# A change to a kernel

A Trainium2 kernel in raw Bass. Each change is traced through the code before it is run; then its result is given, and at the end why.

## The inputs

From the reference program:

~~~python
kernel_name = 'mk_gnn_preln_d2_gnn_r64_61bb0b'
~~~

The reference program's inputs, by name, type and shape:

~~~text
x: float32 [10000, 512]
src: int32 [15000]
dst: int32 [15000]
L0_gnn_W_l: float32 [3, 512, 512]
L0_gnn_W_r: float32 [3, 512, 512]
L0_gnn_b: float32 [3, 512]
L0_gnn_ln_g: float32 [3, 512]
L0_gnn_ln_b: float32 [3, 512]
L1_gnn_Ws_self: float32 [3, 512, 512]
L1_gnn_Ws_neigh: float32 [3, 512, 512]
L1_gnn_bs: float32 [3, 512]
~~~

## The kernel

This version passes the check below. Parts that the changes do not touch are left out, as marked.

~~~python
import concourse.bass as bass
from concourse import mybir
from contextlib import ExitStack
F32 = mybir.dt.float32
F32R = mybir.dt.float32r
BF16 = mybir.dt.bfloat16
I32 = mybir.dt.int32
ALU = mybir.AluOpType
ACT = mybir.ActivationFunctionType
AX = mybir.AxisListType
ds = bass.ds
P = 128
LN_EPS = 1e-5
def build_gnn(nc, x, src, dst, W_l, W_r, b0, ln_g, ln_b, Ws_self, Ws_neigh, b1, out):
    N, D = x.shape
    E = src.shape[0]
    KC = D // P
    LA, LB = W_l.shape[0], Ws_self.shape[0]
    L = LA + LB
    QUAD = 4
    NQ = -(-N // (QUAD * P))
    NT = NQ * QUAD
    NP = NT * P
    EP = max(p for p in range(1, P + 1) if E % p == 0)
    EC = E // EP
    CB = max(b for b in range(1, 7) if EC % (2 * b) == 0)
    LG = 8
    EK = -(-E // (P * LG)) * LG
    UNIT = 2 * P
    CH = 2 * (NT + E // UNIT + 1)
    FAR = 1 << 20
    node_tab = nc.dram_tensor("node_tab", (NP, 2), F32, kind="Internal").ap()
    comp_tab = nc.dram_tensor("comp_tab", (P * EK, 2), I32, kind="Internal").ap()
    edge_tab = nc.dram_tensor("edge_tab", (P * CH, 4), F32, kind="Internal").ap()
    H = [nc.dram_tensor(f"h{l}", (NP, D), F32, kind="Internal").ap() for l in range(L)]
    x1_dram = nc.dram_tensor("x1", (NP, D), F32, kind="Internal").ap()
    wp = [nc.dram_tensor(f"wp{l}", (P, 4, KC * D), F32, kind="Internal").ap() for l in range(L)]
    ctx = ExitStack()
    with ctx:
        def sb(name, shape, dt):
            return ctx.enter_context(nc.sbuf_tensor(name, shape, dt))
        def sem(name):
            return ctx.enter_context(nc.semaphore(name))
        banks = [ctx.enter_context(nc.psum_tensor(f"bank{i}", [P, 512], F32)) for i in range(8)]
# ... lines 45 to 59 left out
        bias = sb("bias", [P, L, D], F32)
        gain = sb("gain", [P, LA, D], F32)
        shift = sb("shift", [P, LA, D], F32)
        bsum = sb("bsum", [P, LA], F32)
        G = sb("G", [P, QUAD, 2, D], F32)
# ... lines 65 to 68 left out
        OUT = sb("OUT", [P, QUAD, D], F32)
        wtmp, wcen = OUT[:, 0:2, :], OUT[:, 2:4, :]
        W = sb("W", [P, 4, KC, D], F32R)
# ... lines 72 to 85 left out
        Y = sb("Y", [P, QUAD, D], F32)
# ... lines 87 to 93 left out
        HB, T1, T2, SQ = work[:, 0:2, :], work[:, 2, :], work[:, 3, :], work[:, 4, :]
# ... lines 95 to 122 left out
        X = sb("X", [P, QUAD, KC, P], F32)
        XR = sb("XR", [P, QUAD, D], F32)
        xhi = sb("xhi", [P, 2, KC, P], F32R)
        xlo = sb("xlo", [P, 2, KC, P], F32R)
        vhi = sb("vhi", [P, KC, P], F32R)
        vlo = sb("vlo", [P, KC, P], F32R)
        stat = sb("stat", [P, 2, 4], F32)
# ... lines 130 to 132 left out
        ymvb = sb("ymvb", [P, 6], F32)
        ymv = sb("ymv", [P, 2, 2], F32)
        ystat = sb("ystat", [P, 2, 4], F32)
        row_in = [X[:, :, :, :].rearrange("p q c k -> p q (c k)"), XR[:, :, :]]
        row_out = G[:, :, :, :].rearrange("p (b a) c d -> p b (a c) d", b=2)
        S = sb("S", [P, QUAD, 2, P], F32R)
        ghi = sb("ghi", [P, 2, D], F32R)
        glo = sb("glo", [P, 2, D], F32R)
        V = sb("V", [P, D], F32)
        XG = sb("XG", [P, 2, D], F32)
        XS = sb("XS", [P, 2, P], F32)
# ... lines 144 to 208 left out
        y_staged = sem("y_staged")
        y_loaded = [sem(f"y_loaded{j}") for j in range(QUAD)]
        x1_ready = sem("x1_ready")
        x1_stored = [sem(f"x1_stored{j}") for j in range(QUAD)]
        y_link = sem("y_link")
        y_stats = sem("y_stats")
        y_std = sem("y_std")
        y_norm = sem("y_norm")
        x_loaded = [sem(f"x_loaded{j}") for j in range(QUAD)]
        x1_loaded = [sem(f"x1_loaded{j}") for j in range(QUAD)]
# ... lines 219 to 222 left out
        xr_ready = sem("xr_ready")
        h_ready = sem("h_ready")
        hb_ready = sem("hb_ready")
        sq_ready = sem("sq_ready")
        std_ready = sem("std_ready")
        ln_chain = sem("ln_chain")
        out_ready = sem("out_ready")
# ... lines 230 to 237 left out
        vhi_ready = sem("vhi_ready")
        vlo_ready = sem("vlo_ready")
# ... lines 240 to 244 left out
        fin_stored = [sem(f"fin_stored{j}") for j in range(QUAD)]
        waits_passed = {e: sem(f"waits_passed_{e}") for e in ("SP", "Pool", "DVE")}
        H_CREDIT = QUAD
        OUT_CREDIT = QUAD
        HB_CREDIT = 2
        S_CREDIT = QUAD
        G_CREDIT = QUAD
        psT = [banks[0], banks[1]]
        psH = [banks[2], banks[3]]
        psV, psVT = banks[4], banks[5]
        block = ctx.enter_context(nc.Block())
        def wait_alone(eng, name, value):
            eng.wait_ge(name, value)
            eng.sem_inc(waits_passed[eng.engine.name], 1)
        def within(value, low, high):
            return nc.s_assert_within(value, low, high,
                                      skip_runtime_bounds_check_because="the tables and loops keep it there")
        def heavy_quads(eng, qh, nh):
            with eng.Fori(0, nh) as h:
                yield within(qh + h, 0, NQ - 1), h
        def quad_before(q):
            return within(q - 1, 0, NQ - 2)
        def first_heavy(eng):
            return (eng.value_load(scal_i[0:1, 0:1], min_val=0, max_val=NQ - 1),
                    eng.value_load(scal_i[0:1, 5:6], min_val=1, max_val=NQ))
        @block.sync
        def _(sp):
# ... lines 272 to 303 left out
            def load_tile(l, q, j):
                n = (l * NQ + q) * QUAD + j
                wait_alone(sp, h_ready, n + 1)
                if l < LA:
                    if not (l == 0 and isinstance(q, int) and q == 0):
                        wait_alone(sp, xr_ready, n + 1 - QUAD)
                sp.dma_start(X[:, j, :, :], H[l][ds((QUAD * q + j) * P, P), :]
                             .rearrange("p (c k) -> p c k", c=KC)).then_inc(x_loaded[j], 16)
            def load_x1(q, j):
                wait_alone(sp, out_ready, ((L - 1) * NQ + q) * QUAD + j + 1)
                sp.dma_start(XR[:, j, :], x1_dram[ds((QUAD * q + j) * P, P), :]).then_inc(x1_loaded[j], 16)
            def store_tile(l, q, j):
                n = (l * NQ + q) * QUAD + j
                wait_alone(sp, out_ready, n + 1 + OUT_CREDIT)
                sp.dma_start(H[l + 1][ds((QUAD * q + j) * P, P), :], OUT[:, j, :]).then_inc(out_stored[j], 16)
            def store_x1(q, j):
                wait_alone(sp, x1_ready, QUAD * q + j + 1)
                sp.dma_start(x1_dram[ds((QUAD * q + j) * P, P), :], Y[:, j, :]).then_inc(x1_stored[j], 16)
            for l in range(L):
                if l:
                    sp.wait_ge(h_ready, l * NT + H_CREDIT)
                sp.dma_start(W[:, 0:2, :, :].bitcast(F32).rearrange("p m c n -> p m (c n)"), wp[l][:, 0:2, :]).then_inc(W_loaded[0], 16)
                sp.dma_start(W[:, 2:4, :, :].bitcast(F32).rearrange("p m c n -> p m (c n)"), wp[l][:, 2:4, :]).then_inc(W_loaded[1], 16)
# ... lines 327 to 333 left out
                with sp.Fori(0, NQ - 1) as q:
                    for j in range(QUAD):
# ... lines 336 to 338 left out
                        if l == LA - 1:
                            store_x1(q, j)
                        if l < L - 1:
                            store_tile(l, q, j)
                if l < L - 1:
                    for j in range(QUAD):
                        if l == LA - 1:
                            store_x1(NQ - 1, j)
                        store_tile(l, NQ - 1, j)
                if l == LA - 1:
                    for j in range(QUAD):
                        sp.wait_ge(x1_stored[j], 16 * NQ)
        @block.gpsimd
        def _(pool):
# ... lines 353 to 436 left out
            def gather_neighbours(l, q, h, j):
                t = QUAD * q + j
                hn = QUAD * (l * nh + h) + j
                unit = pool.value_load(unit_i[0:1, 0, ds(t, 1)], min_val=0, max_val=CH // 2 - 1)
                more = pool.value_load(unit_i[0:1, 1, ds(t, 1)], min_val=0, max_val=E // UNIT)
                extra = pool.value_load(unit_i[0:1, 2, ds(t, 1)], min_val=0, max_val=CH // 2)
                wait_alone(pool, glo_ready, hn + 1)
                wait_alone(pool, g_summed, hn + 1)
                nc.gpsimd.tensor_copy(stage_i[:, j, :], edge_row[:, ds(2 * unit, 2)]).then_inc(g_staged, 1)
                nc.gpsimd.tensor_copy(stage_f[:, j, :].rearrange("p (a t) -> p a t", a=2),
                                      edge_dw[:, ds(2 * unit, 2), :]).then_inc(g_staged, 1)
                wait_alone(pool, g_staged, 2 * hn + 2)
                for c in range(2):
                    pool.indirect_dma_start(
                        out=G[:, j, c, :], out_offset=None, in_=H[l],
                        in_offset=bass.IndirectOffsetOnAxis(ap=stage_i[:, j, c:c + 1], axis=0)).then_inc(g_loaded[j], 16)
                for c in range(2):
                    last = nc.gpsimd.tensor_scalar(S[:, j, c, :], iota[:, 0:P], stage_f[:, j, 2 * c:2 * c + 1],
                                                   None, ALU.is_equal)
                last.then_inc(s_built, 1)
                with pool.If(more > 0):
                    with pool.Fori(0, more) as k:
                        e = l * extra_all + extra + k
                        u = within(unit + k + 1, 1, CH // 2 - 1)
                        wait_alone(pool, xg_used, e + 1)
                        nc.gpsimd.tensor_copy(xstage_i[:, :], edge_row[:, ds(2 * u, 2)]).then_inc(xg_staged, 1)
                        nc.gpsimd.tensor_copy(xstage_f[:, :].rearrange("p (a t) -> p a t", a=2),
                                              edge_dw[:, ds(2 * u, 2), :]).then_inc(xg_staged, 1)
                        wait_alone(pool, xg_staged, 2 * e + 2)
                        for c in range(2):
                            pool.indirect_dma_start(
                                out=XG[:, c, :], out_offset=None, in_=H[l],
                                in_offset=bass.IndirectOffsetOnAxis(ap=xstage_i[:, c:c + 1], axis=0)).then_inc(xg_loaded, 16)
                        nc.gpsimd.tensor_scalar(XS[:, 0, :], iota[:, 0:P], xstage_f[:, 0:1],
                                                xstage_f[:, 1:2], ALU.is_equal, ALU.mult)
                        nc.gpsimd.tensor_scalar(XS[:, 1, :], iota[:, 0:P], xstage_f[:, 2:3],
                                                xstage_f[:, 3:4], ALU.is_equal, ALU.mult).then_inc(xs_built, 1)
            def gather_x_again(q, j):
                n = QUAD * q + j
                wait_alone(pool, out_ready, (LA - 1) * NT + n + 1)
                with pool.If(q > 0):
                    wait_alone(pool, x1_stored[j], 16 * q)
                nc.gpsimd.tensor_copy(astage[:, j:j + 1], pos_read_i[:, ds(n, 1)]).then_inc(y_staged, 1)
                wait_alone(pool, y_staged, n + 1)
                pool.indirect_dma_start(
                    out=Y[:, j, :], out_offset=None, in_=x,
                    in_offset=bass.IndirectOffsetOnAxis(ap=astage[:, j:j + 1], axis=0)).then_inc(y_loaded[j], 16)
            pool.sem_inc(fin_staged, QUAD)
            def scatter_out(q, j):
                n = QUAD * q + j
                if not isinstance(q, int):
                    n = within(n, 0, NT - 1)
                wait_alone(pool, out_ready, (L - 1) * NT + n + 1 + OUT_CREDIT)
                nc.gpsimd.tensor_copy(astage[:, j:j + 1], pos_node_i[:, ds(n, 1)]).then_inc(fin_staged, 1)
                wait_alone(pool, fin_staged, n + 1 + QUAD)
                pool.indirect_dma_start(
                    out=out, out_offset=bass.IndirectOffsetOnAxis(ap=astage[:, j:j + 1], axis=0),
                    in_=OUT[:, j, :], in_offset=None, bounds_check=N - 1, oob_is_err=False).then_inc(fin_stored[j], 16)
            for l in range(L):
# ... lines 496 to 501 left out
                if l < L - 1:
                    if l == LA - 1:
                        with pool.If(qh > 0):
                            with pool.Fori(0, qh) as q:
                                for j in range(QUAD):
                                    gather_x_again(q, j)
                    for q, h in heavy_quads(pool, qh, nh):
                        for j in range(QUAD):
                            gather_neighbours(l, q, h, j)
                            if l == LA - 1:
                                gather_x_again(q, j)
# ... lines 513 to 581 left out
            def turn(l, q, j):
                n = (l * NQ + q) * QUAD + j
                pe.wait_ge(x_loaded[j], 16 * (l * NQ + q) + 16)
                pe.wait_ge(xlo_ready, n + 1)
                for c in range(KC):
                    last = nc.tensor.transpose(psT[j % 2][:, c * P:(c + 1) * P], X[:, j, c, :], ident[:, :])
                last.then_inc(xt_ready, 1)
# ... lines 589 to 608 left out
            def turn_v(l, h, j):
                pe.wait_ge(v_ready, QUAD * (l * nh + h) + j + 1)
                for c in range(KC):
                    last = nc.tensor.transpose(psVT[:, c * P:(c + 1) * P], V[:, c * P:(c + 1) * P], ident[:, :])
                last.then_inc(v_turned, 1)
            def products(h, hi, lo, w, chunks, first, final):
                last = None
                for c in chunks:
                    mm(h, hi[:, c, :], W[:, w, c, :], start=first and c == 0, stop=False, skip_group_check=True)
                    mm(h, hi[:, c, :], W[:, w + 1, c, :], start=False, stop=False, skip_group_check=True)
                    last = mm(h, lo[:, c, :], W[:, w, c, :], start=False, stop=final and c == KC - 1,
                              skip_group_check=True)
                return last
            def tile(l, q, j):
                n = (l * NQ + q) * QUAD + j
                if j < QUAD - 1:
                    turn(l, q, j + 1)
                else:
                    with pe.If(q < NQ - 1):
                        turn(l, within(q + 1, 1, NQ - 1), 0)
                pe.wait_ge(xlo_ready, n + 1 + 2)
                pe.wait_ge(hb_ready, n + 1)
                products(psH[j % 2][:, :], xhi[:, j % 2], xlo[:, j % 2], 0, range(KC), True, True).then_inc(h_ready, 1)
# ... lines 632 to 669 left out
        def _(act):
# ... lines 671 to 689 left out
            def normalise(i, b, free):
                s = 2 * i + b
                act.wait_ge(a_stats, s + 1)
                nc.scalar.activation(ms[:, b, 0, :], mv[:, b, :, 1], ACT.Sqrt, bias=eps[:, 0:1]).then_inc(a_std, 1)
                act.wait_ge(a_norm, s + 1)
                for j in range(QUAD):
                    if free:
                        act.wait_ge(a_stored[QUAD * b + j], 16 * i)
                    nc.scalar.activation(row_out[:, b, j, :], row_in[b][:, j, :], ACT.Relu, bias=ms[:, b, 2, j:j + 1],
                                         scale=ms[:, b, 1, j:j + 1]).then_inc(a_out, 1)
# ... lines 700 to 707 left out
            for j in range(QUAD):
                act.sem_inc(out_stored[j], 16)
            def split(l, q, j):
                n = (l * NQ + q) * QUAD + j
                act.wait_ge(xt_ready, n + 1)
                act.wait_ge(h_ready, n + 1 + H_CREDIT - 2)
                nc.scalar.copy(xhi[:, j % 2, :, :].rearrange("p c k -> p (c k)"), psT[j % 2][:, :]).then_inc(xhi_ready, 1)
                if l < LA:
                    act.wait_ge(out_ready, n + 1)
                    nc.scalar.copy(XR[:, j, :], X[:, j, :, :].rearrange("p c k -> p (c k)")).then_inc(xr_ready, 1)
            def weigh(l, q, h, j):
                hq = l * nh + h
                act.wait_ge(g_loaded[j], 32 * hq + 32)
                act.wait_ge(s_built, QUAD * hq + j + 1)
                act.wait_ge(g_summed, QUAD * hq + j + S_CREDIT)
                for c in range(2):
                    nc.scalar.activation(ghi[:, c, :], G[:, j, c, :], ACT.Copy,
                                         scale=stage_f[:, j, 2 * c + 1:2 * c + 2]).then_inc(ghi_ready, 1)
            def normalise_x1(q, j, m):
                act.wait_ge(y_norm, m + 1 + 2)
                act.wait_ge(out_stored[j], 16 * ((LA - 1) * NQ + q) + 16)
                nc.scalar.activation(OUT[:, j, :], Y[:, j, :], ACT.Relu, bias=ystat[:, j % 2, 2:3],
                                     scale=ystat[:, j % 2, 1:2]).then_inc(out_ready, 1)
            def x1_root(l, q, j, n):
                act.wait_ge(y_stats, n - (LA - 1) * NT + 1)
                nc.scalar.activation(ystat[:, j % 2, 0:1], ymv[:, j % 2, 1:2], ACT.Sqrt,
                                     bias=eps[:, 0:1]).then_inc(y_std, 1)
            def back(l, q, j, n):
                act.wait_ge(hb_ready, n + 1 + HB_CREDIT)
                if l < LA:
                    nc.scalar.activation(SQ, HB[:, j % 2, :], ACT.Square,
                                         accum_out=stat[:, j % 2, 0:1]).then_inc(sq_ready, 1)
                    act.wait_ge(sq_ready, n + 1)
                    nc.scalar.activation(stat[:, j % 2, 1:2], stat[:, j % 2, 0:1], ACT.Sqrt,
                                         bias=eps[:, 0:1], scale=1.0 / D).then_inc(std_ready, 1)
                elif l < L - 1:
                    act.wait_ge(out_stored[j], 16 * (l * NQ + q) + 16)
                    nc.scalar.activation(OUT[:, j, :], HB[:, j % 2, :], ACT.Relu).then_inc(out_ready, 1)
            def split_next(l, q, j):
                if j < QUAD - 1:
                    split(l, q, j + 1)
                else:
                    with act.If(q < NQ - 1):
                        split(l, within(q + 1, 1, NQ - 1), 0)
            def before(l, q, j, do):
                if j:
                    do(l, q, j - 1, (l * NQ + q) * QUAD + j - 1)
                else:
                    with act.If(q > 0):
                        do(l, quad_before(q), QUAD - 1, (l * NQ + q) * QUAD - 1)
            def tile(l, q, j, h=None):
                if h is None:
                    split_next(l, q, j)
                else:
                    act.wait_ge(v_turned, QUAD * (l * nh + h) + j + 1)
                    nc.scalar.copy(vhi[:, :, :].rearrange("p c k -> p (c k)"), psVT[:, :]).then_inc(vhi_ready, 1)
                    if j < QUAD - 1:
                        weigh(l, q, h, j + 1)
                    else:
                        with act.If(q < NQ - 1):
                            weigh(l, within(q + 1, 1, NQ - 1), h + 1, 0)
                if l < L - 1:
                    before(l, q, j, back)
                if h is not None:
                    split_next(l, q, j)
                if l == LA - 1:
                    if j >= 2:
                        normalise_x1(q, j - 2, QUAD * q + j - 2)
                    else:
                        with act.If(q > 0):
                            normalise_x1(quad_before(q), QUAD + j - 2, QUAD * q + j - 2)
                    before(l, q, j, x1_root)
            for l in range(L):
                split(l, 0, 0)
# ... lines 782 to 789 left out
                if l == LA - 1:
                    normalise_x1(NQ - 1, QUAD - 2, NT - 2)
                if l < L - 1:
                    back(l, NQ - 1, QUAD - 1, (l + 1) * NT - 1)
                if l == LA - 1:
                    x1_root(l, NQ - 1, QUAD - 1, (l + 1) * NT - 1)
                    normalise_x1(NQ - 1, QUAD - 1, NT - 1)
        @block.vector
        def _(dve):
            v = nc.vector
            chain = [0]
            def link(ins):
                chain[0] += 1
                ins.then_inc(dve_chain, 1)
                dve.wait_ge(dve_chain, chain[0])
            def bc_in(ap, n):
                return ap.unsqueeze(2).broadcast_to([ap.shape[0], ap.shape[1], n])
            def bc_out(ap, n):
                return ap.unsqueeze(1).broadcast_to([ap.shape[0], n, ap.shape[1]])
# ... lines 809 to 846 left out
            def count_step(i, b, static):
                if not static:
                    dve.wait_ge(cnt_used, i - 1)
                cols = ds(i * CB, CB)
                v.tensor_tensor(oh_hi[:, b, :, :], bc_out(iota_b[0:EP, 0:NT], CB), bc_in(dhi_b[:, cols], NT), ALU.is_equal)
                v.tensor_tensor(oh_lo[:, b, :, 0, :], bc_out(iota_b[0:EP, :], CB), bc_in(dlo_b[:, cols], P),
                                ALU.is_equal).then_inc(cnt_link, 1)
                dve.wait_ge(cnt_link, i + 1)
                v.tensor_tensor(oh_lo[:, b, :, 1, :], oh_lo[:, b, :, 0, :], bc_in(self_b[:, cols], P),
                                ALU.mult).then_inc(cnt_built, 1)
# ... lines 857 to 986 left out
            def in_buckets(k):
                b = within(k + qh0, 0, NQ - 1)
                v.tensor_tensor(bk_eq[:, :, :], bc_in(iota[:, ds(QUAD * b, QUAD)], EK), bc_out(c_bk, QUAD),
                                ALU.is_equal).then_inc(buck_link, 1)
                return ds(QUAD * b, QUAD), ds(QUAD * b, 1)
# ... lines 992 to 1016 left out
            def in_buckets_again(k):
                b = within(k + qh0, 0, NQ - 1)
                v.tensor_tensor(bk_eq[:, :, :], bc_in(iota[:, ds(QUAD * b, QUAD)], EK), bc_out(c_bk, QUAD),
                                ALU.is_equal).then_inc(buck2_link, 1)
                return ds(QUAD * b, QUAD), ds(QUAD * b, 1)
# ... lines 1022 to 1061 left out
            dve.sem_inc(y_link, 3)
            dve.sem_inc(y_norm, 2)
            dve.sem_inc(glo_ready, G_CREDIT)
            dve.sem_inc(ln_chain, 3)
            def split(l, q, j):
                n = (l * NQ + q) * QUAD + j
                dve.wait_ge(xhi_ready, n + 1)
                v.tensor_tensor(xlo[:, j % 2, :, :].rearrange("p c k -> p (c k)"), psT[j % 2][:, :],
                                xhi[:, j % 2, :, :].bitcast(F32).rearrange("p c k -> p (c k)"),
                                ALU.subtract).then_inc(xlo_ready, 1)
            def scale_shift(l, q, j, n):
                dve.wait_ge(std_ready, n + 1)
                v.reciprocal(stat[:, j % 2, 2:3], stat[:, j % 2, 1:2]).then_inc(ln_chain, 1)
                dve.wait_ge(ln_chain, 3 * n + 4)
                v.scalar_tensor_tensor(T1, HB[:, j % 2, :], stat[:, j % 2, 2:3], gain[:, l, :],
                                       ALU.mult, ALU.mult).then_inc(ln_chain, 1)
                dve.wait_ge(ln_chain, 3 * n + 5)
                v.tensor_tensor(T2, T1, shift[:, l, :], ALU.add).then_inc(ln_chain, 1)
            def residual(l, q, j, n):
                dve.wait_ge(ln_chain, 3 * n + 6)
                dve.wait_ge(xr_ready, n + 1)
                if l < LA - 1:
                    dve.wait_ge(out_stored[j], 16 * (l * NQ + q) + 16)
                    v.scalar_tensor_tensor(OUT[:, j, :], T2, 0.0, XR[:, j, :], ALU.max, ALU.add).then_inc(out_ready, 1)
                    return
                m = n - (LA - 1) * NT
                v.scalar_tensor_tensor(T1, T2, 0.0, XR[:, j, :], ALU.max, ALU.add).then_inc(y_link, 1)
                dve.wait_ge(y_link, 3 * m + 4)
                wait_alone(dve, y_loaded[j], 16 * q + 16)
                v.tensor_tensor(Y[:, j, :], Y[:, j, :], T1, ALU.add).then_inc(x1_ready, 1)
                dve.wait_ge(x1_ready, m + 1)
                v.bn_stats(ymvb[:, :], Y[:, j, :]).then_inc(y_link, 1)
                wait_alone(dve, y_link, 3 * m + 5)
                v.bn_aggr(ymv[:, j % 2, :], ymvb[:, :]).then_inc(y_stats, 1)
            def weigh(l, h, j):
                for c in range(2):
                    dve.wait_ge(ghi_ready, 2 * (QUAD * (l * nh + h) + j) + c + 1)
                    last = v.scalar_tensor_tensor(glo[:, c, :], G[:, j, c, :], stage_f[:, j, 2 * c + 1:2 * c + 2],
                                                  ghi[:, c, :].bitcast(F32), ALU.mult, ALU.subtract)
                last.then_inc(glo_ready, 1)
            def complete(l, q, h, j):
                dve.wait_ge(g_summed, QUAD * (l * nh + h) + j + 1 + S_CREDIT)
                dve.wait_ge(x_loaded[j], 16 * (l * NQ + q) + 16)
                v.scalar_tensor_tensor(V[:, :], X[:, j, :, :].rearrange("p c k -> p (c k)"), own[:, ds(QUAD * q + j, 1)],
                                       psV[:, :], ALU.mult, ALU.add).then_inc(v_ready, 1)
            def back(l, q, j, n):
                scale_shift(l, q, j, n)
                residual(l, q, j, n)
            def x1_scale(j, m):
                dve.wait_ge(y_std, m + 1)
                v.reciprocal(ystat[:, j % 2, 1:2], ystat[:, j % 2, 0:1]).then_inc(y_link, 1)
                dve.wait_ge(y_link, 3 * m + 6)
                v.scalar_tensor_tensor(ystat[:, j % 2, 2:3], ymv[:, j % 2, 0:1], -1.0, ystat[:, j % 2, 1:2],
                                       ALU.mult, ALU.mult).then_inc(y_norm, 1)
            def split_next(l, q, j):
                if j < QUAD - 1:
                    split(l, q, j + 1)
                else:
                    with dve.If(q < NQ - 1):
                        split(l, within(q + 1, 1, NQ - 1), 0)
            def before(l, q, j, do):
                if l < LA:
                    if j:
                        do(l, q, j - 1, (l * NQ + q) * QUAD + j - 1)
                    else:
                        with dve.If(q > 0):
                            do(l, quad_before(q), QUAD - 1, (l * NQ + q) * QUAD - 1)
            def tile(l, q, j, h=None):
                n = (l * NQ + q) * QUAD + j
                if h is None:
                    split_next(l, q, j)
                    before(l, q, j, back)
                else:
                    dve.wait_ge(vhi_ready, QUAD * (l * nh + h) + j + 1)
                    v.tensor_tensor(vlo[:, :, :].rearrange("p c k -> p (c k)"), psVT[:, :],
                                    vhi[:, :, :].bitcast(F32).rearrange("p c k -> p (c k)"),
                                    ALU.subtract).then_inc(vlo_ready, 1)
                    if j < QUAD - 1:
                        weigh(l, h, j + 1)
                    else:
                        with dve.If(q < NQ - 1):
                            weigh(l, h + 1, 0)
                    before(l, q, j, scale_shift)
                    split_next(l, q, j)
                    before(l, q, j, residual)
                if h is not None:
                    if j < QUAD - 1:
                        complete(l, q, h, j + 1)
                    else:
                        with dve.If(q < NQ - 1):
                            complete(l, within(q + 1, 1, NQ - 1), h + 1, 0)
                dve.wait_ge(h_ready, n + 1 + H_CREDIT)
                if LA <= l < L - 1:
                    if l > LA or j >= 2:
                        dve.wait_ge(out_ready, n + 1 + OUT_CREDIT - 2)
                    else:
                        dve.wait_ge(out_ready, n + 1 + OUT_CREDIT - 2)
                v.tensor_tensor(HB[:, j % 2, :], psH[j % 2][:, :], bias[:, l, :], ALU.add).then_inc(hb_ready, 1)
                if l == LA - 1:
                    if j:
                        x1_scale(j - 1, QUAD * q + j - 1)
                    else:
                        with dve.If(q > 0):
                            x1_scale(QUAD - 1, QUAD * q - 1)
                if l == L - 1:
                    dve.wait_ge(hb_ready, n + 1 + HB_CREDIT)
                    wait_alone(dve, x1_loaded[j], 16 * q + 16)
                    with dve.If(q > 0):
                        wait_alone(dve, fin_stored[j], 16 * q)
                    v.tensor_tensor(OUT[:, j, :], HB[:, j % 2, :], XR[:, j, :], ALU.add).then_inc(out_ready, 1)
            for l in range(L):
# ... lines 1173 to 1185 left out
                if l < LA:
                    back(l, NQ - 1, QUAD - 1, (l + 1) * NT - 1)
                if l == LA - 1:
                    x1_scale(QUAD - 1, NT - 1)
_INS = ["x", "src", "dst", "L0_gnn_W_l", "L0_gnn_W_r", "L0_gnn_b", "L0_gnn_ln_g", "L0_gnn_ln_b",
        "L1_gnn_Ws_self", "L1_gnn_Ws_neigh", "L1_gnn_bs"]
def kernel(**inputs):
    import numpy as _np
    import concourse.bacc as _bacc
    from concourse import mybir as _mybir
    from concourse.bass_utils import run_bass_kernel_spmd as _run
    nc = _bacc.Bacc("TRN2", target_bir_lowering=False, num_devices=1)
    arrays, args = {}, []
    for name in _INS:
        a = _np.ascontiguousarray(inputs[name])
        arrays[f"in_{name}"] = a
        args.append(nc.dram_tensor(f"in_{name}", a.shape, _mybir.dt.from_np(a.dtype), kind="ExternalInput").ap())
    shape = inputs["x"].shape
    args.append(nc.dram_tensor("out_0", shape, _mybir.dt.float32, kind="ExternalOutput").ap())
    build_gnn(nc, *args)
    r = _run(nc, [arrays], core_ids=[0])
    return r.results[0]["out_0"]
~~~

## The check

Each version is built for the chip and then run in the instruction-level simulator with its race detector on. The run must end, and the outputs must be finite and agree with the reference within bounds. A version can fail by a data race, a semaphore race, a deadlock, NaN or inf, wrong values, a read of memory that it has not written, or a refusal by the build. The simulator fills memory that was never written with NaN and refuses most reads of bytes that still belong to an earlier tile.

## Change 1, to the kernel above

~~~diff
--- before.py
+++ after.py
@@ -210,7 +210,9 @@
         y_loaded = [sem(f"y_loaded{j}") for j in range(QUAD)]
         x1_ready = sem("x1_ready")
         x1_stored = [sem(f"x1_stored{j}") for j in range(QUAD)]
-        y_link = sem("y_link")
+        residual_added = sem("residual_added")
+        y_summed = sem("y_summed")
+        y_rstd = sem("y_rstd")
         y_stats = sem("y_stats")
         y_std = sem("y_std")
         y_norm = sem("y_norm")
@@ -225,7 +227,9 @@
         hb_ready = sem("hb_ready")
         sq_ready = sem("sq_ready")
         std_ready = sem("std_ready")
-        ln_chain = sem("ln_chain")
+        rstd_ready = sem("rstd_ready")
+        h_scaled = sem("h_scaled")
+        h_shifted = sem("h_shifted")
         out_ready = sem("out_ready")
         g_staged = sem("g_staged")
         g_loaded = [sem(f"g_loaded{j}") for j in range(QUAD)]
@@ -247,6 +251,9 @@
         H_CREDIT = QUAD
         OUT_CREDIT = QUAD
         HB_CREDIT = 2
+        RES_CREDIT = QUAD
+        XR_CREDIT = QUAD
+        LAG = QUAD
         S_CREDIT = QUAD
         G_CREDIT = QUAD
         psT = [banks[0], banks[1]]
@@ -305,8 +312,7 @@
                 n = (l * NQ + q) * QUAD + j
                 wait_alone(sp, h_ready, n + 1)
                 if l < LA:
-                    if not (l == 0 and isinstance(q, int) and q == 0):
-                        wait_alone(sp, xr_ready, n + 1 - QUAD)
+                    wait_alone(sp, xr_ready, n + 1)
                 sp.dma_start(X[:, j, :, :], H[l][ds((QUAD * q + j) * P, P), :]
                              .rearrange("p (c k) -> p c k", c=KC)).then_inc(x_loaded[j], 16)
             def load_x1(q, j):
@@ -317,8 +323,12 @@
                 wait_alone(sp, out_ready, n + 1 + OUT_CREDIT)
                 sp.dma_start(H[l + 1][ds((QUAD * q + j) * P, P), :], OUT[:, j, :]).then_inc(out_stored[j], 16)
             def store_x1(q, j):
-                wait_alone(sp, x1_ready, QUAD * q + j + 1)
+                wait_alone(sp, x1_ready, QUAD * q + j + 1 + LAG)
                 sp.dma_start(x1_dram[ds((QUAD * q + j) * P, P), :], Y[:, j, :]).then_inc(x1_stored[j], 16)
+            def store(l, q, j):
+                if l == LA - 1:
+                    store_x1(q, j)
+                store_tile(l, q, j)
             for l in range(L):
                 if l:
                     sp.wait_ge(h_ready, l * NT + H_CREDIT)
@@ -331,20 +341,24 @@
                     load_tile(l, 0, j)
                     if l == L - 1:
                         load_x1(0, j)
-                with sp.Fori(0, NQ - 1) as q:
+                for j in range(QUAD):
+                    load_tile(l, 1, j)
+                    if l == L - 1:
+                        load_x1(1, j)
+                    elif j == QUAD - 1:
+                        store(l, 0, 0)
+                with sp.Fori(1, NQ - 1) as q:
                     for j in range(QUAD):
                         load_tile(l, q + 1, j)
                         if l == L - 1:
                             load_x1(q + 1, j)
-                        if l == LA - 1:
-                            store_x1(q, j)
-                        if l < L - 1:
-                            store_tile(l, q, j)
+                        elif j < QUAD - 1:
+                            store(l, within(q - 1, 0, NQ - 3), j + 1)
+                        else:
+                            store(l, q, 0)
                 if l < L - 1:
-                    for j in range(QUAD):
-                        if l == LA - 1:
-                            store_x1(NQ - 1, j)
-                        store_tile(l, NQ - 1, j)
+                    for q, j in [(NQ - 2, j) for j in range(1, QUAD)] + [(NQ - 1, j) for j in range(QUAD)]:
+                        store(l, q, j)
                 if l == LA - 1:
                     for j in range(QUAD):
                         sp.wait_ge(x1_stored[j], 16 * NQ)
@@ -705,6 +719,8 @@
             act.wait_ge(tables_ready, 1)
             qh, nh = first_heavy(act)
             act.sem_inc(out_ready, OUT_CREDIT)
+            act.sem_inc(xr_ready, XR_CREDIT)
+            act.sem_inc(y_std, LAG)
             for j in range(QUAD):
                 act.sem_inc(out_stored[j], 16)
             def split(l, q, j):
@@ -713,7 +729,10 @@
                 act.wait_ge(h_ready, n + 1 + H_CREDIT - 2)
                 nc.scalar.copy(xhi[:, j % 2, :, :].rearrange("p c k -> p (c k)"), psT[j % 2][:, :]).then_inc(xhi_ready, 1)
                 if l < LA:
-                    act.wait_ge(out_ready, n + 1)
+                    if l < LA - 1:
+                        act.wait_ge(out_ready, n + 1)
+                    else:
+                        act.wait_ge(residual_added, n - l * NT + 1)
                     nc.scalar.copy(XR[:, j, :], X[:, j, :, :].rearrange("p c k -> p (c k)")).then_inc(xr_ready, 1)
             def weigh(l, q, h, j):
                 hq = l * nh + h
@@ -723,16 +742,17 @@
                 for c in range(2):
                     nc.scalar.activation(ghi[:, c, :], G[:, j, c, :], ACT.Copy,
                                          scale=stage_f[:, j, 2 * c + 1:2 * c + 2]).then_inc(ghi_ready, 1)
-            def normalise_x1(q, j, m):
-                act.wait_ge(y_norm, m + 1 + 2)
+            def normalise_x1(l, q, j):
+                act.wait_ge(y_norm, QUAD * q + j + 1 + LAG)
                 act.wait_ge(out_stored[j], 16 * ((LA - 1) * NQ + q) + 16)
                 nc.scalar.activation(OUT[:, j, :], Y[:, j, :], ACT.Relu, bias=ystat[:, j % 2, 2:3],
                                      scale=ystat[:, j % 2, 1:2]).then_inc(out_ready, 1)
-            def x1_root(l, q, j, n):
-                act.wait_ge(y_stats, n - (LA - 1) * NT + 1)
+            def x1_root(l, q, j):
+                act.wait_ge(y_stats, QUAD * q + j + 1 + LAG)
                 nc.scalar.activation(ystat[:, j % 2, 0:1], ymv[:, j % 2, 1:2], ACT.Sqrt,
                                      bias=eps[:, 0:1]).then_inc(y_std, 1)
-            def back(l, q, j, n):
+            def back(l, q, j):
+                n = (l * NQ + q) * QUAD + j
                 act.wait_ge(hb_ready, n + 1 + HB_CREDIT)
                 if l < LA:
                     nc.scalar.activation(SQ, HB[:, j % 2, :], ACT.Square,
@@ -749,12 +769,12 @@
                 else:
                     with act.If(q < NQ - 1):
                         split(l, within(q + 1, 1, NQ - 1), 0)
-            def before(l, q, j, do):
-                if j:
-                    do(l, q, j - 1, (l * NQ + q) * QUAD + j - 1)
+            def lagged(lag, l, q, j, do):
+                if j >= lag:
+                    do(l, q, j - lag)
                 else:
                     with act.If(q > 0):
-                        do(l, quad_before(q), QUAD - 1, (l * NQ + q) * QUAD - 1)
+                        do(l, quad_before(q), QUAD + j - lag)
             def tile(l, q, j, h=None):
                 if h is None:
                     split_next(l, q, j)
@@ -767,17 +787,15 @@
                         with act.If(q < NQ - 1):
                             weigh(l, within(q + 1, 1, NQ - 1), h + 1, 0)
                 if l < L - 1:
-                    before(l, q, j, back)
+                    lagged(1, l, q, j, back)
                 if h is not None:
                     split_next(l, q, j)
                 if l == LA - 1:
-                    if j >= 2:
-                        normalise_x1(q, j - 2, QUAD * q + j - 2)
-                    else:
-                        with act.If(q > 0):
-                            normalise_x1(quad_before(q), QUAD + j - 2, QUAD * q + j - 2)
-                    before(l, q, j, x1_root)
+                    lagged(4, l, q, j, normalise_x1)
+                    lagged(3, l, q, j, x1_root)
             for l in range(L):
+                if l == LA - 1:
+                    act.wait_ge(out_ready, l * NT + OUT_CREDIT)
                 split(l, 0, 0)
                 with act.If(qh > 0):
                     with act.Fori(0, qh) as q:
@@ -787,13 +805,13 @@
                 for q, h in heavy_quads(act, qh, nh):
                     for j in range(QUAD):
                         tile(l, q, j, h)
+                if l < L - 1:
+                    back(l, NQ - 1, QUAD - 1)
                 if l == LA - 1:
-                    normalise_x1(NQ - 1, QUAD - 2, NT - 2)
-                if l < L - 1:
-                    back(l, NQ - 1, QUAD - 1, (l + 1) * NT - 1)
-                if l == LA - 1:
-                    x1_root(l, NQ - 1, QUAD - 1, (l + 1) * NT - 1)
-                    normalise_x1(NQ - 1, QUAD - 1, NT - 1)
+                    for j in range(QUAD):
+                        normalise_x1(l, NQ - 1, j)
+                        if j < QUAD - 1:
+                            x1_root(l, NQ - 1, j + 1)
         @block.vector
         def _(dve):
             v = nc.vector
@@ -1059,40 +1077,70 @@
             qh, nh = first_heavy(dve)
             dve.sem_inc(xlo_ready, 2)
             dve.sem_inc(hb_ready, HB_CREDIT)
-            dve.sem_inc(y_link, 3)
-            dve.sem_inc(y_norm, 2)
             dve.sem_inc(glo_ready, G_CREDIT)
-            dve.sem_inc(ln_chain, 3)
+            dve.sem_inc(residual_added, RES_CREDIT)
+            for late in (rstd_ready, h_scaled, h_shifted, x1_ready, y_summed, y_stats, y_rstd, y_norm):
+                dve.sem_inc(late, LAG)
             def split(l, q, j):
                 n = (l * NQ + q) * QUAD + j
                 dve.wait_ge(xhi_ready, n + 1)
                 v.tensor_tensor(xlo[:, j % 2, :, :].rearrange("p c k -> p (c k)"), psT[j % 2][:, :],
                                 xhi[:, j % 2, :, :].bitcast(F32).rearrange("p c k -> p (c k)"),
                                 ALU.subtract).then_inc(xlo_ready, 1)
-            def scale_shift(l, q, j, n):
-                dve.wait_ge(std_ready, n + 1)
-                v.reciprocal(stat[:, j % 2, 2:3], stat[:, j % 2, 1:2]).then_inc(ln_chain, 1)
-                dve.wait_ge(ln_chain, 3 * n + 4)
+            def reciprocal_std(l, q, j):
+                dve.wait_ge(std_ready, (l * NQ + q) * QUAD + j + 1)
+                v.reciprocal(stat[:, j % 2, 2:3], stat[:, j % 2, 1:2]).then_inc(rstd_ready, 1)
+            def scale(l, q, j):
+                dve.wait_ge(rstd_ready, (l * NQ + q) * QUAD + j + 1 + LAG)
                 v.scalar_tensor_tensor(T1, HB[:, j % 2, :], stat[:, j % 2, 2:3], gain[:, l, :],
-                                       ALU.mult, ALU.mult).then_inc(ln_chain, 1)
-                dve.wait_ge(ln_chain, 3 * n + 5)
-                v.tensor_tensor(T2, T1, shift[:, l, :], ALU.add).then_inc(ln_chain, 1)
-            def residual(l, q, j, n):
-                dve.wait_ge(ln_chain, 3 * n + 6)
-                dve.wait_ge(xr_ready, n + 1)
+                                       ALU.mult, ALU.mult).then_inc(h_scaled, 1)
+            def shift_up(l, q, j):
+                dve.wait_ge(h_scaled, (l * NQ + q) * QUAD + j + 1 + LAG)
+                v.tensor_tensor(T2, T1, shift[:, l, :], ALU.add).then_inc(h_shifted, 1)
+            def residual(l, q, j):
+                n = (l * NQ + q) * QUAD + j
+                dve.wait_ge(h_shifted, n + 1 + LAG)
+                dve.wait_ge(xr_ready, n + 1 + XR_CREDIT)
                 if l < LA - 1:
                     dve.wait_ge(out_stored[j], 16 * (l * NQ + q) + 16)
                     v.scalar_tensor_tensor(OUT[:, j, :], T2, 0.0, XR[:, j, :], ALU.max, ALU.add).then_inc(out_ready, 1)
-                    return
-                m = n - (LA - 1) * NT
-                v.scalar_tensor_tensor(T1, T2, 0.0, XR[:, j, :], ALU.max, ALU.add).then_inc(y_link, 1)
-                dve.wait_ge(y_link, 3 * m + 4)
+                else:
+                    v.scalar_tensor_tensor(T1, T2, 0.0, XR[:, j, :], ALU.max, ALU.add).then_inc(residual_added, 1)
+            def add_x(l, q, j):
+                dve.wait_ge(residual_added, QUAD * q + j + 1 + RES_CREDIT)
                 wait_alone(dve, y_loaded[j], 16 * q + 16)
                 v.tensor_tensor(Y[:, j, :], Y[:, j, :], T1, ALU.add).then_inc(x1_ready, 1)
-                dve.wait_ge(x1_ready, m + 1)
-                v.bn_stats(ymvb[:, :], Y[:, j, :]).then_inc(y_link, 1)
-                wait_alone(dve, y_link, 3 * m + 5)
+            def x1_sums(l, q, j):
+                dve.wait_ge(x1_ready, QUAD * q + j + 1 + LAG)
+                v.bn_stats(ymvb[:, :], Y[:, j, :]).then_inc(y_summed, 1)
+            def x1_stats(l, q, j):
+                wait_alone(dve, y_summed, QUAD * q + j + 1 + LAG)
                 v.bn_aggr(ymv[:, j % 2, :], ymvb[:, :]).then_inc(y_stats, 1)
+            def x1_reciprocal_std(l, q, j):
+                dve.wait_ge(y_std, QUAD * q + j + 1 + LAG)
+                v.reciprocal(ystat[:, j % 2, 1:2], ystat[:, j % 2, 0:1]).then_inc(y_rstd, 1)
+            def x1_scale(l, q, j):
+                dve.wait_ge(y_rstd, QUAD * q + j + 1 + LAG)
+                v.scalar_tensor_tensor(ystat[:, j % 2, 2:3], ymv[:, j % 2, 0:1], -1.0, ystat[:, j % 2, 1:2],
+                                       ALU.mult, ALU.mult).then_inc(y_norm, 1)
+            def add_bias(l, q, j):
+                n = (l * NQ + q) * QUAD + j
+                dve.wait_ge(h_ready, n + 1 + H_CREDIT)
+                if LA <= l < L - 1:
+                    dve.wait_ge(out_ready, n + 1 + OUT_CREDIT - 2)
+                v.tensor_tensor(HB[:, j % 2, :], psH[j % 2][:, :], bias[:, l, :], ALU.add).then_inc(hb_ready, 1)
+            def add_x1(l, q, j):
+                dve.wait_ge(hb_ready, (l * NQ + q) * QUAD + j + 1 + HB_CREDIT)
+                wait_alone(dve, x1_loaded[j], 16 * q + 16)
+                with dve.If(q > 0):
+                    wait_alone(dve, fin_stored[j], 16 * q)
+                v.tensor_tensor(OUT[:, j, :], HB[:, j % 2, :], XR[:, j, :], ALU.add).then_inc(out_ready, 1)
+            def split_next(l, q, j):
+                if j < QUAD - 1:
+                    split(l, q, j + 1)
+                else:
+                    with dve.If(q < NQ - 1):
+                        split(l, within(q + 1, 1, NQ - 1), 0)
             def weigh(l, h, j):
                 for c in range(2):
                     dve.wait_ge(ghi_ready, 2 * (QUAD * (l * nh + h) + j) + c + 1)
@@ -1104,71 +1152,74 @@
                 dve.wait_ge(x_loaded[j], 16 * (l * NQ + q) + 16)
                 v.scalar_tensor_tensor(V[:, :], X[:, j, :, :].rearrange("p c k -> p (c k)"), own[:, ds(QUAD * q + j, 1)],
                                        psV[:, :], ALU.mult, ALU.add).then_inc(v_ready, 1)
-            def back(l, q, j, n):
-                scale_shift(l, q, j, n)
-                residual(l, q, j, n)
-            def x1_scale(j, m):
-                dve.wait_ge(y_std, m + 1)
-                v.reciprocal(ystat[:, j % 2, 1:2], ystat[:, j % 2, 0:1]).then_inc(y_link, 1)
-                dve.wait_ge(y_link, 3 * m + 6)
-                v.scalar_tensor_tensor(ystat[:, j % 2, 2:3], ymv[:, j % 2, 0:1], -1.0, ystat[:, j % 2, 1:2],
-                                       ALU.mult, ALU.mult).then_inc(y_norm, 1)
-            def split_next(l, q, j):
-                if j < QUAD - 1:
-                    split(l, q, j + 1)
+            def lagged(lag, l, q, j, *steps):
+                if j >= lag:
+                    for do in steps:
+                        do(l, q, j - lag)
                 else:
-                    with dve.If(q < NQ - 1):
-                        split(l, within(q + 1, 1, NQ - 1), 0)
-            def before(l, q, j, do):
-                if l < LA:
-                    if j:
-                        do(l, q, j - 1, (l * NQ + q) * QUAD + j - 1)
-                    else:
-                        with dve.If(q > 0):
-                            do(l, quad_before(q), QUAD - 1, (l * NQ + q) * QUAD - 1)
+                    with dve.If(q > 0):
+                        for do in steps:
+                            do(l, quad_before(q), QUAD + j - lag)
+            def split_v(l, h, j):
+                dve.wait_ge(vhi_ready, QUAD * (l * nh + h) + j + 1)
+                v.tensor_tensor(vlo[:, :, :].rearrange("p c k -> p (c k)"), psVT[:, :],
+                                vhi[:, :, :].bitcast(F32).rearrange("p c k -> p (c k)"),
+                                ALU.subtract).then_inc(vlo_ready, 1)
             def tile(l, q, j, h=None):
-                n = (l * NQ + q) * QUAD + j
-                if h is None:
-                    split_next(l, q, j)
-                    before(l, q, j, back)
-                else:
-                    dve.wait_ge(vhi_ready, QUAD * (l * nh + h) + j + 1)
-                    v.tensor_tensor(vlo[:, :, :].rearrange("p c k -> p (c k)"), psVT[:, :],
-                                    vhi[:, :, :].bitcast(F32).rearrange("p c k -> p (c k)"),
-                                    ALU.subtract).then_inc(vlo_ready, 1)
+                if l < L - 1:
+                    lagged(1, l, q, j, add_bias)
+                if h is not None:
+                    split_v(l, h, j)
                     if j < QUAD - 1:
                         weigh(l, h, j + 1)
                     else:
                         with dve.If(q < NQ - 1):
                             weigh(l, h + 1, 0)
-                    before(l, q, j, scale_shift)
-                    split_next(l, q, j)
-                    before(l, q, j, residual)
+                if l < LA:
+                    lagged(2, l, q, j, scale)
+                if l == LA - 1:
+                    lagged(3, l, q, j, x1_stats)
+                split_next(l, q, j)
+                if l < LA:
+                    lagged(1, l, q, j, reciprocal_std)
+                    lagged(2, l, q, j, shift_up, residual)
+                if l == LA - 1:
+                    lagged(3, l, q, j, x1_reciprocal_std)
+                    lagged(2, l, q, j, add_x)
+                    lagged(3, l, q, j, x1_scale)
                 if h is not None:
                     if j < QUAD - 1:
                         complete(l, q, h, j + 1)
                     else:
                         with dve.If(q < NQ - 1):
                             complete(l, within(q + 1, 1, NQ - 1), h + 1, 0)
-                dve.wait_ge(h_ready, n + 1 + H_CREDIT)
-                if LA <= l < L - 1:
-                    if l > LA or j >= 2:
-                        dve.wait_ge(out_ready, n + 1 + OUT_CREDIT - 2)
-                    else:
-                        dve.wait_ge(out_ready, n + 1 + OUT_CREDIT - 2)
-                v.tensor_tensor(HB[:, j % 2, :], psH[j % 2][:, :], bias[:, l, :], ALU.add).then_inc(hb_ready, 1)
                 if l == LA - 1:
-                    if j:
-                        x1_scale(j - 1, QUAD * q + j - 1)
-                    else:
-                        with dve.If(q > 0):
-                            x1_scale(QUAD - 1, QUAD * q - 1)
+                    lagged(2, l, q, j, x1_sums)
                 if l == L - 1:
-                    dve.wait_ge(hb_ready, n + 1 + HB_CREDIT)
-                    wait_alone(dve, x1_loaded[j], 16 * q + 16)
-                    with dve.If(q > 0):
-                        wait_alone(dve, fin_stored[j], 16 * q)
-                    v.tensor_tensor(OUT[:, j, :], HB[:, j % 2, :], XR[:, j, :], ALU.add).then_inc(out_ready, 1)
+                    add_bias(l, q, j)
+                    add_x1(l, q, j)
+            def last_tiles(l):
+                q, j = NQ - 1, QUAD - 1
+                if l < L - 1:
+                    add_bias(l, q, j)
+                if l < LA:
+                    for k in (j - 1, j):
+                        scale(l, q, k)
+                        if l == LA - 1:
+                            x1_stats(l, q, k - 1)
+                        if k == j - 1:
+                            reciprocal_std(l, q, j)
+                        shift_up(l, q, k)
+                        residual(l, q, k)
+                        if l == LA - 1:
+                            x1_reciprocal_std(l, q, k - 1)
+                            add_x(l, q, k)
+                            x1_scale(l, q, k - 1)
+                            x1_sums(l, q, k)
+                if l == LA - 1:
+                    x1_stats(l, q, j)
+                    x1_reciprocal_std(l, q, j)
+                    x1_scale(l, q, j)
             for l in range(L):
                 if l == L - 1:
                     for j in range(QUAD):
@@ -1183,10 +1234,7 @@
                 for q, h in heavy_quads(dve, qh, nh):
                     for j in range(QUAD):
                         tile(l, q, j, h)
-                if l < LA:
-                    back(l, NQ - 1, QUAD - 1, (l + 1) * NT - 1)
-                if l == LA - 1:
-                    x1_scale(QUAD - 1, NT - 1)
+                last_tiles(l)
 _INS = ["x", "src", "dst", "L0_gnn_W_l", "L0_gnn_W_r", "L0_gnn_b", "L0_gnn_ln_g", "L0_gnn_ln_b",
         "L1_gnn_Ws_self", "L1_gnn_Ws_neigh", "L1_gnn_bs"]
 def kernel(**inputs):
~~~

### Trace

1. Hunks in order.
- Semaphores: `y_link` becomes `residual_added`, `y_summed`, `y_rstd`; `ln_chain` becomes `rstd_ready`, `h_scaled`, `h_shifted`.
- Constants: `RES_CREDIT`, `XR_CREDIT` and `LAG`, all 4.
- SP: `load_tile` waits `xr_ready` at `n + 1`; `store_x1` adds `LAG`; stores are regrouped by `store` and run three tiles behind.
- ACT: credits on `xr_ready` and `y_std`; the XR copy in layer LA-1 waits `residual_added`; `normalise_x1` goes from lag 2 to lag 4, `x1_root` from lag 1 to lag 3; new tail; a wait on `out_ready` before layer LA-1.
- DVE: credits; the layer norm is cut into steps with lags 1, 2 and 3 over `HB`, `stat`, `T1`, `T2`, `Y`, `ymvb`, `ymv`, `ystat`, `OUT`; new `last_tiles`.
- Pool: no hunk touches it. `gather_neighbours` and `gather_x_again` keep their waits and order.

2. SP store coverage. Before the loop: (0,0). Trip q=1: (0,1), (0,2), (0,3), (1,0). Last trip q=NQ-2: (NQ-3,1..3), (NQ-2,0). Tail: (NQ-2,1..3), (NQ-1,0..3). Each tile is stored once and in order. `within(q - 1, 0, NQ - 3)` holds for q up to NQ-2.

3. `xr_ready`. With 4 credits, `wait_alone(sp, xr_ready, n + 1)` for n=4 needs 5, which is the copy of tile 0. The old form `n + 1 - QUAD` needed 1 without a credit: the same copy. For n=0..3 the credit is enough. The reader in `residual` waits `n + 1 + XR_CREDIT`, its own copy. Closed.

4. Does the XR copy in layer LA-1 overwrite rows that the previous layer still needs? The first four waits on `residual_added` (1..4) are met by credit alone. `act.wait_ge(out_ready, l * NT + OUT_CREDIT)` precedes `split(l, 0, 0)` and demands every OUT of the layers before, hence every read of XR. At m=4 the wait is for 5, residual 0. The pre-layer wait cannot block itself: ACT has issued `back(l, NQ - 1, QUAD - 1)` and the XR copies before it, which is all that `last_tiles` needs from ACT. Closed.

5. DVE scratch. In tile n: `add_bias(n-1)`, `scale(n-2)`, `x1_stats(n-3)`, `reciprocal_std(n-1)`, `shift_up`/`residual(n-2)`, `x1_reciprocal_std(n-3)`, `add_x(n-2)`, `x1_scale(n-3)`, `x1_sums(n-2)`.
- `T1`: written by `scale(n-2)`, read by `shift_up` after `h_scaled`, rewritten by `residual`, read by `add_x` after `residual_added`; the next write comes one tile later, after `x1_sums(n-2)` has waited for `x1_ready` of `add_x(n-2)`.
- `ymvb`: written by `x1_sums(n-2)` at the end of tile n, read by `x1_stats` in tile n+1 after `y_summed`, before its next write.
- `HB[:, j % 2]`: `add_bias(n)` is in tile n+1, while `scale(n-2)`, the last reader of that slot, was in tile n. `shift_up(n-2)` in tile n waited for `h_scaled` of `scale(n-2)`, and ACT's readers of `HB` preceded `std_ready`, which DVE waited for.
These chains hold.

6. `ystat` between engines. `normalise_x1(n)` reads `ystat[:, j % 2, 1:3]` in ACT tile n+4. The next writer is `x1_reciprocal_std(n+2)`, which waits for `y_std` of n+2. `x1_root(n+2)` is issued in ACT tile n+5, after `normalise_x1(n+1)`. The ACT queue is FIFO, so slot n has been read. The tail alternates `normalise_x1(j)` and `x1_root(j+1)`, which keeps that order. Closed.

7. Does SP stall on its own stores? After loading tile t+4 (which waits for h of t), SP waits for OUT of t-3. `normalise_x1(t-3)` is issued in ACT tile t+1. That tile's `split_next` needs the turn of t+2, whose X was loaded earlier. SP by itself is not in a cycle.

8. Pool against ACT in layer LA-1, heavy quads. Pool runs, per tile n, `gather_neighbours(l, q, h, j)` and then `gather_x_again(q, j)`, whose first line is `wait_alone(pool, out_ready, (LA - 1) * NT + n + 1)`. The credit is 4, so n+1 means n-3 OUTs of this layer: tiles 0..n-4. ACT must therefore have finished `normalise_x1(n-4)`, since in layer LA-1 that call alone increments `out_ready` (`residual` now increments `residual_added`, as it formerly incremented `y_link`).

9. Where is `normalise_x1(n-4)` issued? ACT `tile(l, q, j, h)` with h given has this order: wait `v_turned`, copy `vhi`; `weigh(l, q, h, j + 1)`; `lagged(1, ..., back)`; `split_next`; `lagged(4, ..., normalise_x1)`; `lagged(3, ..., x1_root)`. With lag 4, j is never at or above the lag, so the call is always in `act.If(q > 0)` with index `QUAD + j - 4 = j` of the quad before: tile n-4, in ACT tile n, after `weigh` for tile n+1.

10. Can `weigh(n+1)` pass first? It waits `act.wait_ge(g_loaded[j], 32 * hq + 32)` and `s_built` for tile n+1. Both come only from Pool's `gather_neighbours` of tile n+1, which follows `gather_x_again` of tile n in Pool's program. The indirect DMAs and the S builds of n+1 have not been issued yet.

11. Numbers, with qh=0 and local tiles of layer LA-1. Tiles 0..3: `out_ready` waits are 1..4 above the base, met by credit; Pool gathers neighbours 0..3 and x 0..3. Tile 4 (q=1, j=0): Pool gathers neighbours of 4, then waits for base+5; the value is base+4. ACT tile 3 passes `weigh(4)`; its own `normalise_x1` is skipped, as q is 0. ACT tile 4 waits in `weigh(5)` for `g_loaded[1]` at 32 more than it holds. Pool has not issued the gather of 5. `normalise_x1` of tile 0 stands behind that wait. Neither advances.

12. Does another value of qh escape? `first_heavy` gives nh at least 1. If qh>0, Pool first runs `gather_x_again` for the light tiles; ACT's light tiles have no `weigh`, so they do normalise n-4 in step. At n=4·qh, Pool gathers the neighbours of n and waits for OUT of n-4; ACT tile n is heavy and waits in `weigh(n+1)` before normalising n-4. The same cycle holds. Escape would need NQ=1, but the changed SP code loads quad 1 statically, so NQ is at least 2.

13. Was this cycle open before? The old call was `normalise_x1` at lag 2: tile n-4 was normalised in ACT tile n-2, whose `weigh` needed neighbours only up to n-1, already issued before Pool's wait at n. The two added tiles of lag use up that slack and one tile more.

14. Left-out parts. `heavy_tile`, `sum_neighbours` and `gather_x` are partly hidden, but the Pool loop body and ACT's `tile` are printed. A second producer would upset the exact counts `QUAD * (l * nh + h) + j` and `32 * hq + 32`. No hidden line is needed for the cycle.

15. Weighing. The earlier places (XR credit, scratch rotation, `ystat`, store order) close. The cycle of Pool on `out_ready`, ACT on `g_loaded` is met on every schedule at the first heavy tile with q>0 in layer LA-1. The forecast is a deadlock, with no earlier fault found.

Verdict before the run: it deadlocks (chance of passing: 4 in 100).

### Result

The version deadlocked.

~~~text
DeadlockException: Deadlock detected!
simulate(): machine quiescent with 6 timeline(s) still parked — deadlock:
  Core 0: ACT waits for PL, PL waits for ACT.
  The program has branches, so an instruction said to be still to come may never run.
  Core 0: ACT is stuck at I-10987 (RegisterAlu, just before kernel.py:743): g_loaded1 (Sem218) is 512 and must be >= 544. PL I-3358 (DMACopy, kernel.py:464) would add 16, but comes 33 instructions after I-3268, where PL is stuck; 7 more instructions would add to it.
  Core 0: PL is stuck at I-3268 (EventSemaphore): out_ready (Sem215) is 208 and must be >= 209. ACT I-11043 (Activation, kernel.py:748) would add 1, but comes 19 instructions after I-10987, where ACT is stuck; 33 more instructions would add to it.
  Core 0: PE is stuck at I-7500 (RegisterAlu, just before kernel.py:611): glo_ready (Sem223) is 69 and must be >= 70. DVE I-14174 (TensorScalarPtr, kernel.py:1147) would add 1, but comes 2 instructions after I-14170, where DVE is stuck; 18 more instructions would add to it.
  Core 0: SP is stuck at I-819 (EventSemaphore, just before kernel.py:324): out_ready (Sem215) is 208 and must be >= 209. ACT I-11043 (Activation, kernel.py:748) would add 1, but comes 19 instructions after I-10987, where ACT is stuck; 33 more instructions would add to it.
  Core 0: DVE is stuck at I-14170 (TensorScalarPtr, kernel.py:1147): ghi_ready (Sem222) is 130 and must be >= 131. ACT I-10992 (Activation, kernel.py:743) would add 1, but comes 2 instructions after I-10987, where ACT is stuck; 37 more instructions would add to it.
~~~

## Trying a fix

Steps 8 to 12 found this cycle: ACT lacks g_loaded1 544 (has 512) in `weigh`; PL lacks out_ready 209 (has 208). The repair must issue heavy tile n's `normalise_x1` of n-4 before `weigh` of n+1, keeping lag 4.

~~~diff
--- before.py
+++ after.py
@@ -782,4 +782,6 @@
                     act.wait_ge(v_turned, QUAD * (l * nh + h) + j + 1)
                     nc.scalar.copy(vhi[:, :, :].rearrange("p c k -> p (c k)"), psVT[:, :]).then_inc(vhi_ready, 1)
+                    if l == LA - 1:
+                        lagged(4, l, q, j, normalise_x1)
                     if j < QUAD - 1:
                         weigh(l, q, h, j + 1)
@@ -792,5 +794,6 @@
                     split_next(l, q, j)
                 if l == LA - 1:
-                    lagged(4, l, q, j, normalise_x1)
+                    if h is None:
+                        lagged(4, l, q, j, normalise_x1)
                     lagged(3, l, q, j, x1_root)
             for l in range(L):
~~~

`v_turned` of n follows DVE's `complete(n)`, which follows `x1_scale(n-4)`, so `normalise_x1(n-4)` needs nothing later from ACT. Pool's wait then passes; `store_x1(n-4)` needs only h of n-1. The call still precedes `x1_root` of n-3, so `ystat` order and all counts stand. The risk is a fault in the tail or later layers that the deadlock hid; those printed orders appear closed. Chance of passing: 86 in 100.

The patched version passed the check.

The run confirms that issuing `normalise_x1` of n-4 before `weigh` of n+1 cures the deadlock; the patched version was not run on a chip. "`store_x1(n-4)` needs only h of n-1" is false: it waits for `x1_ready`, and SP's earlier waits include `xr_ready` and the OUT of n-5. For the first heavy tile the call of `complete` is in left-out lines, so the try's order of `complete(n)` after `x1_scale(n-4)` cannot be read there; the printed loops show it for the later heavy tiles. The patch gives up issuing `weigh`, `back` and `split_next` ahead of `out_stored`. Delaying Pool's `gather_x_again` by a tile, behind the next tile's `gather_neighbours`, would also break this cycle (not run), so the try's "must" is too strict.

## Why change 1 failed

The rule comes from the code: each engine runs its own program in order, so a step that frees a slot must not stand behind a wait whose producer needs that slot first. Before the change, lag 2 put the freeing call in ACT tile n-2, whose `weigh` needed only the gather of n-1, already issued. The cycle would hang a chip too (not run).

The trace in hindsight. The forecast was right, and steps 8 to 10 decided it. Step 11 worked the case qh=0; the printed values fit step 12's case better, likely the first heavy tile (j=0, h=0) after light quads: 544 = 32·16+32 gives `l * nh + h` = 16, whereas qh=0 with h=1 would give `l * nh` = 15 and a wait at 4·15+5 = 65, not 209. Step 13's slack recounts correctly: lag 3 would still need only the gather of n, lag 4 needs n+1. In the failing run SP waits for an increment from ACT, as step 7's view that SP alone closes no cycle would have it. Step 14 set the left-out parts aside correctly; nothing rested on them. The failing run does not test the closures in steps 3 to 6 past the stall. The patched version moves `normalise_x1` within the heavy tile, still ahead of `x1_root` as step 6 requires, and passes.

To carry over. When a consumer step that frees a slot is moved to a larger lag, find what its engine waits for earlier in the same tile, and check that the producer issues that before its own wait on the freed slot. Here it was enough to move the freeing step ahead of that wait within the tile, at the same lag.
